# A change to a kernel

A Trainium2 kernel in raw Bass. Each change is traced through the code before it is run; then its result is given, and at the end why.

## The inputs

From the reference program:

~~~python
kernel_name = 'mk_metaformer_d1_conv_nchw256_0f2dba'
_drawn_inputs = setup_inputs
def setup_inputs(seed: int = 0):
    np.random.seed(seed)
    _w = jnp.asarray
    def _rec_inputs():
        import jax
        import jax.numpy as jnp
        _gk = jax.random.key(seed)
        x = -0.0009896 + 1 * jax.random.normal(jax.random.fold_in(_gk, 1), (2, 256, 56, 56), jnp.float32)
        return x
    x = _rec_inputs()
    def _L0_conv_setup():
        import jax, jax.numpy as jnp
        import numpy as np
        K = 7
        NH = 8
        def _window_start(L, k):
            i = jnp.arange(L)
            return jnp.clip(i - k // 2, 0, L - k)
        key = jax.random.key(seed)
        ks = jax.random.split(key, 5)
        B, C, H, W = (2, 256, 56, 56)
        return {'x': jax.random.normal(ks[0], (B, C, H, W), dtype=jnp.float32), 'w_qkv': jax.random.normal(ks[1], (3 * C, C), dtype=jnp.float32) * 0.02, 'b_qkv': jnp.zeros((3 * C,), dtype=jnp.float32), 'rpb': jax.random.normal(ks[2], (NH, 2 * K - 1, 2 * K - 1), dtype=jnp.float32) * 0.02, 'w_proj': jax.random.normal(ks[3], (C, C), dtype=jnp.float32) * 0.02, 'b_proj': jnp.zeros((C,), dtype=jnp.float32)}
    _L0_conv_all = _L0_conv_setup()
    _L0_conv_in = {k: v for k, v in _L0_conv_all.items() if k in ('w_qkv', 'b_qkv', 'rpb', 'w_proj', 'b_proj', )}
    del _L0_conv_all
    def _L0_ffn_setup():
        import jax, jax.numpy as jnp
        import numpy as np
        TOP_K = 2
        key = jax.random.key(seed)
        ks = jax.random.split(key, 4)
        B, L, D, H, E = (8, 4096, 256, 1024, 8)
        s = 0.02
        return {'x': jax.random.normal(ks[0], (B, L, D), jnp.float32), 'Wg': jax.random.normal(ks[1], (D, E), jnp.float32) * s, 'bg': jnp.zeros((E,), jnp.float32), 'W1': jax.random.normal(ks[2], (E, D, H), jnp.float32) * s, 'b1': jnp.zeros((E, H), jnp.float32), 'W2': jax.random.normal(ks[3], (E, H, D), jnp.float32) * s, 'b2': jnp.zeros((E, D), jnp.float32)}
    _L0_ffn_all = _L0_ffn_setup()
    _L0_ffn_in = {k: v for k, v in _L0_ffn_all.items() if k in ('Wg', 'bg', 'W1', 'b1', 'W2', 'b2', )}
    del _L0_ffn_all
    return {
        "x": x,
        "L0_conv_w_qkv": _L0_conv_in["w_qkv"],
        "L0_conv_b_qkv": _L0_conv_in["b_qkv"],
        "L0_conv_rpb": _L0_conv_in["rpb"],
        "L0_conv_w_proj": _L0_conv_in["w_proj"],
        "L0_conv_b_proj": _L0_conv_in["b_proj"],
        "L0_ffn_Wg": _L0_ffn_in["Wg"],
        "L0_ffn_bg": _L0_ffn_in["bg"],
        "L0_ffn_W1": _L0_ffn_in["W1"],
        "L0_ffn_b1": _L0_ffn_in["b1"],
        "L0_ffn_W2": _L0_ffn_in["W2"],
        "L0_ffn_b2": _L0_ffn_in["b2"],
    }
def setup_inputs(seed=0):
    import zlib
    import numpy as np
    out = dict(_drawn_inputs(seed))
    spreads = {'L0_conv_b_qkv': (0.0, 0.1),
     'L0_conv_b_proj': (0.0, 0.1),
     'L0_ffn_bg': (0.0, 0.1),
     'L0_ffn_b1': (0.0, 0.307),
     'L0_ffn_b2': (0.0, 0.1)}
    factors = {'L0_conv_w_qkv': 3.096, 'L0_conv_rpb': 28.237}
    for name, (base, spread) in spreads.items():
        noise = np.random.default_rng([zlib.crc32(name.encode()), seed]).standard_normal(out[name].shape)
        drawn = base * np.exp(spread * noise) if base else spread * noise
        out[name] = jnp.asarray(drawn.astype(out[name].dtype))
    for name, factor in factors.items():
        out[name] = (out[name] * factor).astype(out[name].dtype)
    return out
~~~

## The kernel

This version passes the check below. Parts that the changes do not touch are left out, as marked.

~~~python
import math
import concourse.bass as bass
from concourse import mybir
from contextlib import ExitStack
F32 = mybir.dt.float32
F16 = mybir.dt.float16
BF16 = mybir.dt.bfloat16
I32 = mybir.dt.int32
U32 = mybir.dt.uint32
ALU = mybir.AluOpType
ACT = mybir.ActivationFunctionType
AX = mybir.AxisListType
B, C, H, W = 2, 256, 56, 56
TOKENS = B * H * W
KC = C // 128
NH, HD, WIN = 8, 32, 7
HALF = WIN // 2
QR, QC = 8, 8
TQ = QR * QC
QT = 112
HP = NH // 2
VW = 4 * HD + 2
VROW = HP * VW
KR, KCOL = QR + WIN - 1, QC + WIN - 1
KEYS = KR * KCOL
BANDS = H // QR
COLS = W // QC
BAND = QR * W
GROUPS = TOKENS // BAND
TPG = BAND // QT
TILES = TOKENS // QT
# ... lines 32 to 35 left out
BIAS_R, BIAS_C = KR + HALF * 2, KCOL + HALF * 2
PAD_R, PAD_C = BIAS_R + QR - 1, BIAS_C + QC - 1
RPB = 2 * WIN - 1
E, FH = 8, 1024
HC = FH // 128
ST = 256
# ... lines 42 to 51 left out
LAST_G = TOKENS // 128 - GPS * (STEPS_C - 1)
WSCALE = 64.0
EW = KC * FH
WCH = EW // 2
MAXT = (TOKENS + ST - 1) // ST
def row_offset(r):
# ... lines 58 to 67 stand in the diff
        def sem(name):
            return c.enter_context(nc.semaphore(name))
        id_a = sb("a_ident", [128, 128], F32)
        w_f = sb("a_w", [128, KC, 3 * C], F32)
# ... lines 72 to 78 stand in the diff
        st6 = sb("a_st6", [QT, 2, TPG, 6], F32)
        st2 = sb("a_st2", [QT, 2, TPG, 2], F32)
        sd = sb("a_sd", [QT, 2, TPG], F32)
        rs = sb("a_rs", [QT, 2, TPG], F32)
        xt_hi = sb("a_xt_hi", [128, 2, KC, BAND], F16)
# ... lines 84 to 90 stand in the diff
        ps_t = c.enter_context(nc.psum_tensor("a_ps_t", [128, KC, 512], F32))
        ps_q = c.enter_context(nc.psum_tensor("a_ps_q", [128, 4, 512], F32))
        ps_v = c.enter_context(nc.psum_tensor("a_ps_v", [128, 2, 512], F32))
        consts = sem("a_consts")
# ... lines 95 to 101 stand in the diff
        var_ok = sem("a_var_ok")
        sd_ok = sem("a_sd_ok")
        xn_ok = sem("a_xn_ok")
        t_ok = sem("a_t_ok")
        hi_ok = sem("a_hi_ok")
        xt_ok = sem("a_xt_ok")
        q_ok = sem("a_q_ok")
# ... lines 109 to 119 stand in the diff
        stored_hi = [sem(f"a_stored_hi{i}") for i in range(2)]
        stored_lo = [sem(f"a_stored_lo{i}") for i in range(2)]
# ... lines 122 to 131 stand in the diff
            @block.sync
            def _(sp):
                def load(s, tok):
                    sp.dma_start(xg[:, s], x[bass.ds(tok, BAND), :].rearrange("(t p) c -> p t c", p=QT)
                                 ).then_inc(x_in[s], 16)
                def load_w1(s, e):
                    sp.dma_start(w1_in[:, s], w1[:, bass.ds(e, 1), s * WCH:(s + 1) * WCH
                                                 ].rearrange("p a n -> p (a n)")).then_inc(w1_ld[s], 16)
                def step(s, tok, e, left):
                    if left >= 1:
                        sp.wait_ge(x_used, s + 1)
                    if left >= 3:
                        load(1 - s, tok + 3 * BAND)
                    sp.wait_ge(w1_free, s + 1)
# ... lines 146 to 148 left out
                    sp.dma_start(qk_hi[:, :, bass.ds(tok, BAND)], o_hi[:, s]).then_inc(stored_hi[s], 16)
                    sp.dma_start(qk_lo[:, :, bass.ds(tok, BAND)], o_lo[:, s]).then_inc(stored_lo[s], 16)
                    sp.wait_ge(v_out, s + 1)
                    sp.dma_start(v_rows[bass.ds(tok, BAND), :].rearrange("(t p) c -> p t c", p=QT),
                                 v_sb[:, s].rearrange("p (t h) d -> p t (h d)", t=TPG)).then_inc(stored_v[s], 16)
                load(0, 0)
# ... lines 155 to 161 stand in the diff
                sp.wait_ge(x_used, 1)
                sp.sem_inc(x_used, -1)
                load(0, 2 * BAND)
                for s in range(2):
                    sp.wait_ge(w1_free, s + 1)
                    load_w1(s, 1)
                sp.sem_inc(w1_free, -2)
                with sp.Fori(0, GROUPS // 2 - 2) as i:
                    for s in range(2):
                        step(s, (2 * i + s) * BAND, i + 2, 3)
                    for q in (x_used, w1_free, qk_out, v_out):
                        sp.sem_inc(q, -2)
                step(0, (GROUPS - 4) * BAND, E - 1, 3)
                step(1, (GROUPS - 3) * BAND, E - 1, 2)
                for q in (x_used, w1_free, qk_out, v_out):
                    sp.sem_inc(q, -2)
                step(0, (GROUPS - 2) * BAND, None, 1)
                step(1, (GROUPS - 1) * BAND, None, 0)
            @block.vector
            def _(dve):
                dve.memset(v_sb[:, :, :, 2 * HD:2 * HD + 2], 1.0)
# ... lines 183 to 189 stand in the diff
                    for t in range(TPG):
                        last = dve.bn_stats(st6[:, s, t, :], xg[:, s, t, :])
                    last.then_inc(stat, 1)
                    dve.wait_ge(stat, 1)
                    for t in range(TPG):
                        last = dve.bn_aggr(st2[:, s, t, :], st6[:, s, t, :])
                    last.then_inc(var_ok, 1)
                def scale(s):
# ... lines 198 to 202 left out
                    for t in range(TPG):
                        last = dve.tensor_scalar(xn[:, s, t, :], xg[:, s, t, :], st2[:, s, t, 0:1], rs[:, s, t:t + 1],
                                                 ALU.subtract, ALU.mult)
                    last.then_inc(xn_ok, 1)
                def low_half(s):
                    dve.wait_ge(hi_ok, 1)
                    dve.sem_inc(hi_ok, -1)
                    dve.tensor_tensor(xt_lo[:, s], ps_t[:, :, 0:BAND], xt_hi[:, s], ALU.subtract).then_inc(xt_ok, 1)
                def step(s, last):
                    if not last:
                        normalise(1 - s)
                    dve.wait_ge(stored_lo[s], 16)
# ... lines 215 to 231 stand in the diff
                            low.then_inc(x_used, 1)
                    low.then_inc(qk_out, 1)
# ... lines 234 to 253 stand in the diff
                dve.tensor_copy(w_hi[:, 1], w_f[:, 1]).then_inc(scaled, 1)
# ... lines 255 to 260 stand in the diff
                step(0, False)
                step(1, True)
                for s in range(2):
                    dve.wait_ge(stored_lo[s], 16)
            @block.scalar
            def _(act):
                for s in range(2):
                    act.sem_inc(stored_hi[s], 16)
                    act.sem_inc(stored_v[s], 16)
                def roots(s):
                    act.wait_ge(var_ok, 1)
                    act.sem_inc(var_ok, -1)
                    act.activation(sd[:, s, :], st2[:, s, :, 1], ACT.Sqrt, bias=eps[:, :]).then_inc(sd_ok, 1)
                def high_half(s):
# ... lines 275 to 284 stand in the diff
                    act.wait_ge(stored_hi[s], 16)
# ... lines 286 to 308 stand in the diff
                step(0, E - 1, False)
                step(1, E - 1, True)
                for s in range(2):
                    act.wait_ge(stored_hi[s], 16)
# ... lines 313 to 327 stand in the diff
                pool.wait_ge(pad_in, 16)
                pool.dma_start(rpb_pad, pad[:, :, :]).then_inc(pad_in, 16)
                pool.wait_ge(pad_in, 32)
# ... lines 331 to 337 stand in the diff
                        pool.dma_start(bias[h * TQ + i * QC:h * TQ + (i + 1) * QC],
                                       rpb_cols[:, h * HP:(h + 1) * HP, QR - 1 - i:QR - 1 - i + BIAS_R, :]
# ... lines 340 to 351 stand in the diff
                pe.wait_ge(ident_in, 16)
                parts = ((w_hi, xt_hi), (w_hi, xt_lo), (w_lo, xt_hi))
                def transposes(s):
                    pe.wait_ge(xn_ok, 1)
                    pe.sem_inc(xn_ok, -1)
                    for k in range(KC):
                        for t in range(TPG):
                            last = pe.transpose(ps_t[:, k, t * QT:(t + 1) * QT], xn[:, s, t, k * 128:(k + 1) * 128],
                                                id_a[0:QT, 0:QT])
                    last.then_inc(t_ok, 1)
                def step(s, last):
# ... lines 363 to 387 stand in the diff
                step(0, False)
                step(1, True)
def stage_b(nc, qk_hi, qk_lo, v_rows, bias, q_mask, k_mask, ident16, attn):
    with ExitStack() as c:
        def sb(name, shape, dt):
            return c.enter_context(nc.sbuf_tensor(name, shape, dt))
        def sem(name):
            return c.enter_context(nc.semaphore(name))
        K2 = 2 * KEYS
        LANES = 2 * TQ
        PVW = 2 * HD + 2
        id_b = sb("b_ident", [128, 128], F16)
        q_st1 = sb("b_q1", [128, 2, HP, 2, BAND], F16)
        q_st2 = sb("b_q2", [96, 2, HP, 2, BAND], F16)
        k_st1 = sb("b_k1", [128, 2, HP, KR * W], F16)
        k_st2 = sb("b_k2", [96, 2, HP, KR * W], F16)
        v_st = sb("b_v", [CK, COLS, 2, VROW], F16)
# ... lines 405 to 408 left out
        inv = sb("b_inv", [LANES, 2, HP], F32)
        o_sb = sb("b_o", [LANES, COLS, HP, HD], F32)
        ps_s = c.enter_context(nc.psum_tensor("b_ps_s", [128, 4, 512], F32))
# ... lines 412 to 416 left out
        v_in = [sem(f"b_v_in{i}") for i in range(COLS)]
# ... lines 418 to 431 left out
        v_free = sem("b_v_free")
        qk_used = sem("b_qk_used")
        stored = [sem(f"b_stored{i}") for i in range(COLS)]
        grid = attn.rearrange("(b h w) c -> b h w c", b=B, h=H)
        v_grid = v_rows.rearrange("(b h w) c -> b h w c", b=B, h=H)
        TP = 2 * COLS
        SPT = HP // 2
        SPS = COLS * SPT
# ... lines 440 to 442 left out
        def earlier(k, lag, first):
            return k - lag if k >= lag else (None if first else k - lag + STEPS)
        def tile_of(j):
            return j // SPT if j is not None and j < STEPS and j % SPT == 0 else None
        with nc.Block() as block:
            @block.sync
            def _(sp):
                sp.dma_start(id_b[:, :], ident16).then_inc(ident_in, 16)
                k_rows = ((k_st1, 0, 0, qk_hi), (k_st1, 32, 0, qk_lo), (k_st1, 64, 1, qk_hi),
                          (k_st1, 96, 1, qk_lo), (k_st2, 0, 0, qk_hi), (k_st2, 32, 1, qk_hi))
                q_rows = ((q_st1, 0, 0, qk_hi), (q_st1, 32, 0, qk_hi), (q_st1, 64, 1, qk_hi),
                          (q_st1, 96, 1, qk_hi), (q_st2, 0, 0, qk_lo), (q_st2, 32, 1, qk_lo))
                def load_k(s, r0, rows):
                    for dst, row, h, src in rows:
                        sp.dma_start(dst[row:row + 32, s, :, :],
                                     src[:, 2 + h, bass.ds(s * H * W + r0 * W, KR * W)].rearrange("(h d) n -> d h n", d=HD)
                                     ).then_inc(band_in[s], 16)
                def load_q(s, r, rows):
                    for dst, row, h, src in rows:
                        sp.dma_start(dst[row:row + 32, s, :, h, :],
                                     src[:, h, bass.ds(s * H * W + r * BAND, BAND)].rearrange("(h d) n -> d h n", d=HD)
                                     ).then_inc(band_in[s], 16)
                def load_mask(s, r):
                    cls = 0 if r == 0 else (2 if r == BANDS - 1 else 1)
                    sp.dma_start(k_st2[64:96, s], k_mask[cls].rearrange("p (a n) -> p a n", a=1
                                                                       ).to_broadcast([32, HP, KR * W])
# ... lines 469 to 483 left out
                def pair(r, r0, r_next, r0_next):
                    for s in range(2):
                        for t in range(COLS):
                            n = s * COLS + t
                            sp.wait_ge(v_free, n + 1)
# ... lines 489 to 498 left out
                    sp.sem_inc(v_free, -TP)
# ... lines 500 to 504 left out
                for s in range(2):
                    sp.dma_start(q_st2[64:96, s].rearrange("p a h n -> p (a h) n"),
                                 q_mask.rearrange("p (a n) -> p a n", a=1).to_broadcast([32, 2 * HP, BAND])
                                 ).then_inc(q_mask_in, 16)
                for t in range(COLS):
# ... lines 510 to 512 left out
                pair(0, 0, 1, QR - HALF)
                with sp.Fori(1, BANDS - 2) as r:
                    pair(r, r * QR - HALF, r + 1, (r + 1) * QR - HALF)
                pair(BANDS - 2, (BANDS - 2) * QR - HALF, BANDS - 1, H - KR)
                pair(BANDS - 1, H - KR, None, None)
            @block.tensor
            def _(pe):
# ... lines 520 to 523 left out
                def scores(j):
                    s, t = j // SPS, j // SPT % COLS
# ... lines 526 to 528 left out
                    for u in range(2):
                        hp = 2 * (j % SPT) + u
                        for rows, q, k in ((128, q_st1, k_st1), (96, q_st2, k_st2)):
                            mm = pe.matmul(ps_s[:, j % 4, u * KEYS:(u + 1) * KEYS],
                                           q[0:rows, s, hp].rearrange("p h (q t) -> p t (h q)", t=COLS)[:, t, :],
# ... lines 534 to 536 left out
                    mm.then_inc(s_ok, 1)
# ... lines 538 to 546 left out
                def values(j, signal=None):
                    n = j // SPT
                    t = n % COLS
# ... lines 550 to 554 left out
                    for u in range(2):
                        hp = 2 * (j % SPT) + u
                        terms = [(m, half, part) for m in range(2) for half, part in ((0, 0), (0, 1), (1, 0))]
                        for i, (m, half, part) in enumerate(terms):
                            width = 2 * HD if part else PVW
                            at = hp * VW + part * PVW
# ... lines 561 to 566 left out
                def pair(first, last):
# ... lines 568 to 571 left out
                    for k in range(STEPS + (V_LAG if last else 0)):
                        tr, va = (earlier(k, lag, first) for lag in (T_LAG, V_LAG))
# ... lines 574 to 589 left out
            def _(dve):
                dve.memset(q_st1[:, :, :, :, :].rearrange("p s a h n -> p (s a h n)").bitcast(F32), 0.0).then_inc(q_clear, 1)
                dve.memset(p16[:, :, :].rearrange("p a n -> p (a n)").bitcast(F32), 0.0).then_inc(clear, 1)
                def bias_and_max(j, u, off):
                    t, hp = j // SPT % COLS, 2 * (j % SPT) + u
                    y, xx = off + WIN - 1, key_col(t) - t * QC + WIN - 1
                    dve.wait_ge(s_ok, j + 1)
                    dve.tensor_tensor_reduce(
                        out=s_sb[:, j % 4, u * KEYS:(u + 1) * KEYS].rearrange("p (r w) -> p r w", w=KCOL),
                        in0=ps_s[:, j % 4, u * KEYS:(u + 1) * KEYS].rearrange("p (r w) -> p r w", w=KCOL),
                        in1=bias[:, hp, y:y + KR, xx:xx + KCOL], scale=-1.0, scalar=3.0e38, op0=ALU.add, op1=ALU.min,
                        accum_out=neg_max[:, j % 4, u:u + 1]).then_inc(m_ok, 1)
                for t in range(COLS):
                    dve.sem_inc(stored[t], 32)
                def pair(off, first, last):
# ... lines 605 to 612 left out
                    def heads(n):
                        return ps_o[:, n % 2, 0:HP * PVW].rearrange("p (a d) -> p a d", d=PVW)
                    def invert(n):
                        take(o_ok)
                        dve.reciprocal(inv[:, n % 2, :], heads(n)[:, :, 2 * HD]).then_inc(norm, 1)
                    def normalise(n):
                        dve.wait_ge(stored[n % COLS], 32)
                        dve.sem_inc(stored[n % COLS], -32)
                        take(norm)
                        for h in range(2):
                            lanes = slice(h * TQ, (h + 1) * TQ)
                            done = dve.tensor_tensor(
                                o_sb[lanes, n % COLS], heads(n)[lanes, :, h * HD:(h + 1) * HD],
                                inv[lanes, n % 2, :].rearrange("p (a b) -> p a b", b=1).to_broadcast([TQ, HP, HD]),
                                ALU.mult)
                        done.then_inc(scaled, 1)
                    def release():
                        take(scaled)
                        dve.sem_inc(o_out, 1)
                        dve.sem_inc(v_free, 1)
                        dve.sem_inc(o_free, 1)
                    for k in range(STEPS + (FREE_LAG + 1 if last else 0)):
                        if k < STEPS:
                            bias_and_max(k, 0, off)
                        if tile_of(earlier(k, FREE_LAG, first)) is not None:
# ... lines 638 to 640 left out
                        n, ca = tile_of(earlier(k, NORM_LAG, first)), earlier(k, CAST_LAG, first)
# ... lines 642 to 654 left out
                for t in range(COLS):
                    dve.wait_ge(stored[t], 32)
            @block.scalar
            def _(act):
                def exponential(j, u):
                    act.wait_ge(m_ok, 2 * j + u + 1)
                    p = s_sb[:, j % 4, u * KEYS:(u + 1) * KEYS]
                    act.activation(p, p, ACT.Exp, bias=neg_max[:, j % 4, u:u + 1], scale=-1.0).then_inc(p_ok, 1)
                def store(r, n):
                    act.wait_ge(o_out, 1)
                    act.sem_inc(o_out, -1)
                    s, t = n // COLS, n % COLS
                    for h in range(2):
                        act.dma_start(grid[s, bass.ds(r * QR, QR), t * QC:(t + 1) * QC, h * 128:(h + 1) * 128],
                                      o_sb[h * TQ:(h + 1) * TQ, t].rearrange("p a d -> p (a d)")
                                      ).then_inc(stored[t], 16)
                def pair(r, first, last):
                    used = 0
                    for k in range(STEPS + (STORE_LAG + 1 if last else 0)):
# ... lines 674 to 676 left out
                        n = tile_of(earlier(k, STORE_LAG, first))
# ... lines 678 to 692 left out
            def _(pool):
                pool.memset(q_st2[:, :, :, :, :].rearrange("p s a h n -> p (s a h n)").bitcast(F32), 0.0).then_inc(q_clear, 1)
                def pair(first, last):
                    used = 0
                    for k in range(STEPS + (CAST_LAG if last else 0)):
                        j = earlier(k, CAST_LAG, first)
                        if j is not None and j < STEPS:
                            used += 1
                            pool.wait_ge(hi_ok, used)
                            pool.tensor_tensor(p16[:, j % 4, K2:2 * K2], s_sb[:, j % 4, :], p16[:, j % 4, 0:K2],
                                               ALU.subtract).then_inc(lo_ok, 1)
# ... lines 704 to 708 left out
def stage_c(nc, x, attn, wproj, bproj, wg, bg, ident, w2, consts, tri, tok_no, tiles, b1, b2, ident16, x1_out, slots_dram,
            spare, carry, w2s, keep):
    with ExitStack() as c:
        def sb(name, shape, dt):
            return c.enter_context(nc.sbuf_tensor(name, shape, dt))
        def sem(name):
            return c.enter_context(nc.semaphore(name))
# ... lines 716 to 718 left out
        b_f = sb("c_b_f", [128, C], F32)
        b_part = sb("c_b_part", [128, C], BF16)
        b_rows = sb("c_b_rows", [128, C], BF16)
        even = sb("c_even", [128, 128], BF16)
# ... lines 723 to 744 left out
        w_in = sb("c_w_in", [128, 2, WCH], F32)
# ... lines 746 to 751 left out
        first = sb("c_first", [1, E + 1], F32)
# ... lines 753 to 814 left out
        with nc.Block() as block:
            @block.sync
            def _(sp):
# ... lines 818 to 821 left out
                def load_w2(p):
                    sp.dma_start(w_in[:, p % 2], w2[:, p // 2, (p % 2) * WCH:(p % 2 + 1) * WCH]).then_inc(w2_ld[p % 2], 16)
# ... lines 824 to 826 left out
                sp.dma_start(b_f[:, :], bproj.to_broadcast([128, C])).then_inc(b_ld, 16)
# ... lines 828 to 830 left out
                sp.dma_start(b_g[:, :], bg.to_broadcast([128, E])).then_inc(k_in, 16)
                sp.dma_start(cf[:, :], consts).then_inc(k_in, 16)
# ... lines 833 to 935 left out
            def _(act):
                act.wait_ge(ready, 1)
                def take_attention(i):
                    act.wait_ge(a_tr, i + 1)
                    n = groups(i) * 128
                    act.copy(at[:, :, 0:n], ps_a[:, :, 0:n]).then_inc(at_ok, 1)
                def roots(i):
                    act.wait_ge(var_ok, i + 1)
                    n = groups(i)
                    act.activation(sd[:, i % 2, 0:n], st2[:, i % 2, 0:n, 1], ACT.Sqrt, bias=eps[:, :]).then_inc(sd_ok, 1)
                def normalise(i):
# ... lines 947 to 949 left out
                    for g in range(groups(i)):
                        last = act.activation(xn[:, i % 2, g, :], x1[:, i % 2, g, :], ACT.Identity,
                                              bias=shift[:, i % 2, g:g + 1], scale=rs[:, i % 2, g:g + 1])
                    last.then_inc(xn_ok, 1)
                def high_half(i):
# ... lines 955 to 958 left out
                    act.copy(xs16[:, i % XS_RING, 0:n, 0:C], xn[:, i % 2, 0:n]).then_inc(hi_ok, 1)
                def take_xn(i):
                    act.wait_ge(x_tr, i + 1)
                    n = groups(i) * 128
                    act.copy(xt[:, :, 0:n], ps_x[:, :, 0:n]).then_inc(xt_ok, 1)
                def high_w2(p):
                    act.wait_ge(w2_ld[p % 2], 16 * (p // 2 + 1))
                    act.activation(w2_part(0, p), w_in[:, p % 2], ACT.Copy, scale=WSCALE).then_inc(w2_hi, 1)
# ... lines 967 to 996 left out
            def _(dve):
                count = [0]
                def link(ins):
                    ins.then_inc(own, 1)
                    count[0] += 1
                    dve.wait_ge(own, count[0])
                def bias_rows():
                    dve.wait_ge(b_ld, 16)
                    dve.memset(b_rows[96:128, :], 0.0)
                    dve.memset(even[:, :], 1.0 / 32)
                    dve.memset(eps[:, :], 1e-5)
                    dve.memset(hot[:, :, :, :].rearrange("p s b e -> p (s b e)").bitcast(F32), 0.0)
                    for n in range(3):
                        link(dve.tensor_copy(b_part[:, :], b_f[:, :]))
                        dve.tensor_copy(b_rows[32 * n:32 * n + 32, :], b_part[32 * n:32 * n + 32, :])
                        if n < 2:
                            link(dve.tensor_tensor(b_f[:, :], b_f[:, :], b_part[:, :], ALU.subtract))
                    dve.wait_ge(k_in, 80)
                    dve.tensor_copy(carry[:, :], base).then_inc(ready, 1)
                def residual(i):
# ... lines 1017 to 1022 left out
                    if n == GPS:
                        dve.tensor_tensor(x1[:, s].rearrange("p (b g) c -> p b (g c)", b=2), ps_p[:, :, :],
                                          x_sb[:, s].rearrange("p (b g) c -> p b (g c)", b=2), ALU.add).then_inc(add_ok, 1)
                    else:
                        dve.tensor_tensor(x1[:, s, 0, :], ps_p[:, 0, 0:C], x_sb[:, s, 0, :], ALU.add).then_inc(add_ok, 1)
# ... lines 1028 to 1060 left out
                def place(i):
# ... lines 1062 to 1066 left out
                    dve.tensor_tensor(carry[:, :], ps_r[:, n * E:(n + 1) * E], carry[:, :], ALU.add).then_inc(pos_ok, 1)
# ... lines 1068 to 1102 left out
                bias_rows()
# ... lines 1104 to 1117 left out
def tables():
    import numpy as np
    p = np.arange(128)[:, None]
    route = [np.arange(E)[None] + 0 * p, CAP * np.arange(E)[None] + 0 * p]
    tiles = [CAP * np.arange(E + 1), np.arange(NT), ST * np.arange(MAXT)]
    tri = np.zeros((128, 2, 128), np.float32)
    tri[:, 0, :] = p < np.arange(128)[None]
    tri[:, 1, :] = 1
    spare = np.zeros((ST, ROW), np.int32)
    spare[:, TAIL] = TOKENS + np.arange(ST)
    tok_no = 128 * np.arange(STEPS_C * GPS)[None] + p
    return (np.concatenate(route, 1).astype(np.float32), np.concatenate(tiles)[None].astype(np.float32), tri,
            spare, tok_no.astype(np.int32))
C_CONSTS = 2 * E
T_CONSTS = E + 1 + NT + MAXT
def stage_e(nc, slots_dram, out, w1s, w2s, keep):
    with ExitStack() as c:
        def sb(name, shape, dt):
            return c.enter_context(nc.sbuf_tensor(name, shape, dt))
        def sem(name):
            return c.enter_context(nc.semaphore(name))
# ... lines 1139 to 1154 left out
        ps_h = c.enter_context(nc.psum_tensor("e_ps_h", [128, 4, 512], F32))
        ps_y = c.enter_context(nc.psum_tensor("e_ps_y", [128, 2, 512], F32))
# ... lines 1157 to 1175 left out
        with nc.Block() as block:
# ... lines 1177 to 1190 left out
            def _(pool):
                def weigh(j):
                    pool.wait_ge(gap_ok, 1)
                    pool.sem_inc(gap_ok, -1)
                    pool.tensor_tensor(ex[:, :], gap[:, j, :, 0], gap[:, j, :, 1], ALU.add).then_inc(sum_ok, 1)
# ... lines 1196 to 1200 left out
                    pool.tensor_scalar(ex[:, :], ex[:, :], 1.0, None, ALU.add).then_inc(sum_ok, 1)
# ... lines 1202 to 1206 left out
                def send(j, n):
# ... lines 1208 to 1213 left out
                    for h in range(2):
                        last = pool.tensor_scalar(y_sb[:, s, h, :], y_f[:, s, h, :], gate[:, j, h:h + 1], None, ALU.mult)
# ... lines 1216 to 1219 left out
                    for h in range(2):
                        pool.indirect_dma_start(out=out, out_offset=bass.IndirectOffsetOnAxis(
                            ap=xg[:, j, h, TAIL:TAIL + 1], axis=0), in_=y_sb[:, s, h, :], in_offset=None,
                            compute_op=ALU.add).then_inc(y_done, 16)
# ... lines 1224 to 1242 left out
            def _(pe):
# ... lines 1244 to 1251 left out
                def up(m, e, first):
# ... lines 1253 to 1255 left out
                    for hc in range(HC):
                        if not first or hc >= 4:
                            pe.wait_ge(gs_ok, hc - 3 + (0 if first else HC))
                        n = 0
                        for k in range(KC):
                            for w, p in ((0, 0), (0, 1), (1, 0)):
                                a = k * FH + hc * 128
                                mm = pe.matmul(ps_h[:, hc % 4, 0:ST],
                                               w1s[:, bass.ds(e, 1), w, a:a + 128].rearrange("p a n -> p (a n)"),
                                               xt[:, s, :, 2 * p + k, :], start=n == 0, stop=n == 3 * KC - 1)
                                n += 1
                        mm.then_inc(h_ok, 1)
                    if not first:
                        pe.sem_inc(gs_ok, -HC)
                def down(m, e):
                    s = m % 2
                    for h in range(2):
                        n = 0
                        for hc in range(HC):
                            for g, w in ((g_hi, 0), (g_hi, 1), (g_lo, 0)):
                                a = hc * C
                                mm = pe.matmul(ps_y[:, s, h * C:(h + 1) * C], g[:, s, hc, h * 128:(h + 1) * 128],
# ... lines 1278 to 1280 left out
                    mm.then_inc(y_ok, 1)
# ... lines 1282 to 1301 left out
            def _(act):
                with act.Fori(0, NT // 2) as i:
                    for j in range(2):
                        e = act.value_load(tile_expert[0:1, bass.ds(2 * i + j, 1)], min_val=0, max_val=E - 1)
                        for hc in range(HC):
                            act.wait_ge(h_ok, j * HC + hc + 1)
                            act.activation(gf[:, hc % 4, :], ps_h[:, hc % 4, 0:ST], ACT.Gelu,
                                           bias=b1_sb[:, bass.ds(e * HC + hc, 1)], scale=1.0 / WSCALE).then_inc(g_ok, 1)
                    act.sem_inc(h_ok, -2 * HC)
            @block.vector
            def _(dve):
                def take_x(m, n):
# ... lines 1314 to 1319 left out
                    for h in range(2):
                        last = dve.tensor_scalar(gap[:, j, h, :], xg_f[:, j, h, TAIL + 1 + E:TAIL + 3 + E],
                                                 xg_f[:, j, h, bass.ds(e + (TAIL + 1), 1)], 80.0, ALU.subtract, ALU.min)
                    last.then_inc(gap_ok, 1)
                def split(s):
                    for hc in range(HC):
# ... lines 1326 to 1328 left out
                        dve.tensor_tensor(g_lo[:, s, hc, :], gf[:, hc % 4, :], g_hi[:, s, hc, :], ALU.subtract
# ... lines 1330 to 1332 left out
                def take_y(j, n, begins):
# ... lines 1334 to 1340 left out
                    dve.scalar_tensor_tensor(y_f[:, s], ps_y[:, s, :].rearrange("p (h c) -> p h c", h=2),
                                             1.0 / WSCALE, b2_sb[:, bass.ds(e, 1), :].to_broadcast([128, 2, C]),
                                             ALU.mult, ALU.add).then_inc(yf_ok, 1)
# ... lines 1344 to 1364 left out
def masks():
    import numpy as np
    q = np.zeros((32, QR, W), np.float16)
    for i in range(QR):
        q[i, i, :] = 1
    for w in range(W):
        q[QR + w % MODC, :, w] = 1
    k = np.full((3, 32, KR, W), NEG, np.float16)
    for cls, r in enumerate((0, 1, BANDS - 1)):
        r0 = QR * r + row_offset(r)
        for i in range(QR):
            s = min(max(QR * r + i - HALF, 0), H - WIN) - r0
            k[cls, i, s:s + WIN, :] = 0
    for w in range(W):
        a, b = col_windows(w)
        k[:, QR + w % MODC, :, a:b] = 0
    return q.reshape(32, QR, COLS, QC).transpose(0, 1, 3, 2).reshape(32, BAND), k.reshape(3, 32, KR * W)
def program(nc, t, out):
    def scratch(name, shape, dt):
        return nc.dram_tensor(name, shape, dt, kind="Internal").ap()
    qk_hi = scratch("qk_hi", [128, 4, TOKENS], F16)
    qk_lo = scratch("qk_lo", [128, 4, TOKENS], F16)
    v_rows = scratch("v_rows", [TOKENS, VROW], F16)
    rpb_pad = scratch("rpb_pad", [NH, PAD_R, PAD_C], F32)
    rpb_cols = scratch("rpb_cols", [QC, NH, PAD_R, BIAS_C], F32)
    attn = scratch("attn", [TOKENS, C], F32)
    slots = scratch("slots", [ROWS, ROW], I32)
# ... lines 1392 to 1398 stand in the diff
        carry = c.enter_context(nc.sbuf_tensor("carry", [128, E], F32))
        keep = {n: c.enter_context(nc.sbuf_tensor(f"keep_{n}", shape, dt)) for n, shape, dt in (
            ("id", [128, 128], F16), ("b1", [128, E * HC], F32), ("b2", [128, E, C], F32),
            ("tile_expert", [1, NT], I32), ("row_no", [1, NT], I32))}
        stage_c(nc, t["x"], attn, t["wproj"], t["bproj"], t["wg"], t["bg"], t["ident"], t["w2"], t["route"], t["tri"],
                t["tok_no"], t["tiles"], t["b1"], t["b2"], t["ident16"], out, slots, t["spare"], carry, w2s, keep)
        stage_e(nc, slots, out, w1s, w2s, keep)
def kernel(**inputs):
    import ml_dtypes
    import numpy as np
    import concourse.bacc as bacc
    from concourse.bass_utils import run_bass_kernel_spmd as run
    q_mask, k_mask = masks()
    paired = 2 * C + np.arange(C).reshape(2, HP, HD).transpose(1, 0, 2).reshape(-1)
    order = np.concatenate([np.arange(2 * C), paired])
    route, tiles, tri, spare, tok_no = tables()
    arrays = {
# ... lines 1416 to 1422 stand in the diff
        "wg": inputs["L0_ffn_Wg"].reshape(KC, 128, E).transpose(1, 0, 2),
        "bg": inputs["L0_ffn_bg"].reshape(1, E),
        "w1": inputs["L0_ffn_W1"].reshape(E, KC, 128, FH).transpose(2, 0, 1, 3).reshape(128, E, EW),
        "b1": inputs["L0_ffn_b1"].reshape(E * HC, 128).T,
        "w2": inputs["L0_ffn_W2"].reshape(E, HC, 128, C).transpose(2, 0, 1, 3).reshape(128, E, EW),
        "b2": inputs["L0_ffn_b2"].reshape(1, E * C),
        "ident": np.eye(128, dtype=np.float32),
        "ident16": np.eye(128, dtype=np.float16),
# ... lines 1431 to 1438 left out
    arrays = {f"in_{n}": np.ascontiguousarray(a) for n, a in arrays.items()}
# ... lines 1440 to 1445 left out
    return np.ascontiguousarray(np.transpose(got[:TOKENS].reshape(B, H, W, C), (0, 3, 1, 2)))
~~~

## The check

Each version is built for the chip and then run in the instruction-level simulator with its race detector on. The run must end, and the outputs must be finite and agree with the reference within bounds. A version can fail by a data race, a semaphore race, a deadlock, NaN or inf, wrong values, a read of memory that it has not written, or a refusal by the build. The simulator fills memory that was never written with NaN and refuses most reads of bytes that still belong to an earlier tile.

## Change 1, to the kernel above

~~~diff
--- before.py
+++ after.py
@@ -58,10 +58,7 @@
     return 0 if r == 0 else (-2 * HALF if r == BANDS - 1 else -HALF)
 def key_col(t):
     return min(max(QC * t - HALF, 0), W - KCOL)
-def split_on_act(act, w_in, hi):
-    act.activation(hi, w_in, ACT.Copy, scale=WSCALE)
-    return act.activation(w_in, w_in, ACT.Copy, scale=WSCALE)
-def stage_a(nc, x, wqkv, bqk, bv, rpb, w1, ident, rpb_pad, rpb_cols, qk_hi, qk_lo, v_rows, bias, w1s):
+def stage_a(nc, x, wqkv, bqk, brow, rpb, w1, ident, rpb_pad, rpb_cols, qk_hi, qk_lo, v_rows, bias, w1s):
     with ExitStack() as c:
         def sb(name, shape, dt):
             return c.enter_context(nc.sbuf_tensor(name, shape, dt))
@@ -72,7 +69,10 @@
         w_hi = sb("a_w_hi", [128, KC, 3 * C], F16)
         w_lo = sb("a_w_lo", [128, KC, 3 * C], F16)
         b_qk = sb("a_b_qk", [128, 4], F32)
-        b_v = sb("a_b_v", [QT, C], F32)
+        b_f = sb("a_b_f", [128, 2 * C], F32)
+        b_part = sb("a_b_part", [128, 2 * C], BF16)
+        b_rows = sb("a_b_rows", [128, 2 * C], BF16)
+        even = sb("a_even", [128, BAND], BF16)
         eps = sb("a_eps", [QT, 1], F32)
         xg = sb("a_x", [QT, 2, TPG, C], F32)
         xn = sb("a_xn", [QT, 2, TPG, C], F32)
@@ -84,7 +84,6 @@
         xt_lo = sb("a_xt_lo", [128, 2, KC, BAND], F16)
         o_hi = sb("a_o_hi", [128, 2, 4, BAND], F16)
         o_lo = sb("a_o_lo", [128, 2, 4, BAND], F16)
-        v_f = sb("a_v_f", [QT, 2, TPG, C], F32)
         v_sb = sb("a_v", [QT, 2, TPG * HP, VW], F16)
         w1_in = sb("a_w1_in", [128, 2, WCH], F32)
         pad = sb("a_pad", [NH, PAD_R, PAD_C], F32)
@@ -95,7 +94,6 @@
         ident_in = sem("a_ident_in")
         scaled = sem("a_scaled")
         w_ok = sem("a_w_ok")
-        b_ok = sem("a_b_ok")
         x_in = [sem(f"a_x_in{i}") for i in range(2)]
         x_used = sem("a_x_used")
         stat = sem("a_stat")
@@ -109,11 +107,11 @@
         qh_ok = sem("a_qh_ok")
         qk_out = sem("a_qk_out")
         v_ok = sem("a_v_ok")
-        v_read = sem("a_v_read")
-        vf_ok = sem("a_vf_ok")
         vh_ok = sem("a_vh_ok")
+        v_free = sem("a_v_free")
         v_out = sem("a_v_out")
-        v_used = sem("a_v_used")
+        b_step = sem("a_b_step")
+        even_ok = sem("a_even_ok")
         w1_ld = [sem(f"a_w1_ld{i}") for i in range(2)]
         w1_hi = sem("a_w1_hi")
         w1_free = sem("a_w1_free")
@@ -122,10 +120,14 @@
         stored_v = [sem(f"a_stored_v{i}") for i in range(2)]
         pad_step = sem("a_pad_step")
         pad_in = sem("a_pad_in")
-        def by_row(t2):
-            return t2.rearrange("p (r t w) -> p r t w", r=QR, t=COLS)
-        def by_tile(buf, s, m):
-            return buf[:, s, m, :].rearrange("p (r w t) -> p r t w", r=QR, t=COLS) if m < 2 else by_row(buf[:, s, m, :])
+        def chunk(ps, m):
+            return ps[:, m, 0:BAND].rearrange("p (r t w) -> p r w t", r=QR, t=COLS) if m < 2 else ps[:, m, 0:BAND]
+        def kept(buf, s, m):
+            return buf[:, s, m, :].rearrange("p (r w t) -> p r w t", r=QR, t=COLS) if m < 2 else buf[:, s, m, :]
+        def v_part(s, b, n):
+            return v_sb[:, s, 2 * b * HP:2 * (b + 1) * HP, n * (2 * HD + 2):n * (2 * HD + 2) + 2 * HD]
+        def v_sum(b):
+            return ps_v[0:QT, b, :].rearrange("p (a d) -> p a d", d=2 * HD)
         def w1_part(n, e, s):
             return w1s[:, bass.ds(e, 1), n, s * WCH:(s + 1) * WCH].rearrange("p a n -> p (a n)")
         with nc.Block() as block:
@@ -155,7 +157,7 @@
                 sp.dma_start(id_a[:, :], ident).then_inc(ident_in, 16)
                 sp.dma_start(w_f[:, :, :], wqkv).then_inc(consts, 16)
                 sp.dma_start(b_qk[:, :], bqk).then_inc(consts, 16)
-                sp.dma_start(b_v[:, :], bv.to_broadcast([QT, C])).then_inc(consts, 16)
+                sp.dma_start(b_f[:, :], brow.to_broadcast([128, 2 * C])).then_inc(consts, 16)
                 load(1, BAND)
                 for s in range(2):
                     load_w1(s, 0)
@@ -183,7 +185,7 @@
                 dve.memset(eps[:, :], 1e-6)
                 dve.sem_inc(stored_lo[0], 16)
                 dve.sem_inc(stored_lo[1], 16)
-                dve.sem_inc(v_used, 2)
+                dve.sem_inc(v_free, 2)
                 def normalise(s):
                     dve.wait_ge(x_in[s], 16)
                     dve.sem_inc(x_in[s], -16)
@@ -215,17 +217,11 @@
                     dve.sem_inc(stored_lo[s], -16)
                     for m in range(4):
                         dve.wait_ge(qh_ok, m + 1)
-                        b = b_qk[:, m:m + 1]
                         if m < 2:
-                            for t in range(COLS):
-                                low = dve.scalar_tensor_tensor(
-                                    by_tile(o_lo, s, m)[:, :, t, :],
-                                    by_row(ps_q[:, m, 0:BAND])[:, :, t, :], b,
-                                    by_tile(o_hi, s, m)[:, :, t, :],
-                                    ALU.add, ALU.subtract)
+                            low = dve.tensor_tensor(kept(o_lo, s, m), chunk(ps_q, m), kept(o_hi, s, m), ALU.subtract)
                         else:
-                            low = dve.scalar_tensor_tensor(o_lo[:, s, m, :], ps_q[:, m, 0:BAND], b, o_hi[:, s, m, :],
-                                                           ALU.add, ALU.subtract)
+                            low = dve.scalar_tensor_tensor(kept(o_lo, s, m), chunk(ps_q, m), b_qk[:, m:m + 1],
+                                                           kept(o_hi, s, m), ALU.add, ALU.subtract)
                         if m == 0 and not last:
                             scale(1 - s)
                         if m == 1 and not last:
@@ -234,20 +230,28 @@
                     dve.sem_inc(qh_ok, -4)
                     if not last:
                         low_half(1 - s)
-                    dve.wait_ge(v_used, 1)
-                    dve.sem_inc(v_used, -1)
-                    for t in range(0, TPG, 2):
-                        dve.wait_ge(v_ok, t // 2 + 1)
-                        add = dve.tensor_tensor(v_f[:, s, t:t + 2, :],
-                                                ps_v[0:QT, t // 2, :].rearrange("p (t c) -> p t c", t=2),
-                                                b_v[:, :].rearrange("p (a c) -> p a c", a=1).to_broadcast([QT, 2, C]),
-                                                ALU.add)
-                        add.then_inc(vf_ok if t else v_read, 1)
-                    dve.sem_inc(v_ok, -2)
+                    for b in range(2):
+                        dve.wait_ge(vh_ok, b + 1)
+                        low = dve.tensor_tensor(v_part(s, b, 1), v_sum(b), v_part(s, b, 0), ALU.subtract)
+                        low.then_inc(v_out if b else v_free, 1)
+                    dve.sem_inc(vh_ok, -2)
+                    dve.sem_inc(v_free, 1)
+                def link(ins, n):
+                    ins.then_inc(b_step, 1)
+                    dve.wait_ge(b_step, n)
+                def bias_rows():
+                    link(dve.tensor_scalar(b_f[:, 0:C], b_f[:, 0:C], HD ** -0.5, None, ALU.mult), 1)
+                    dve.memset(b_rows[96:128, :], 0.0)
+                    dve.memset(even[:, :], 1.0 / 32)
+                    for n in range(3):
+                        link(dve.tensor_copy(b_part[:, :], b_f[:, :]), 2 * n + 2)
+                        last = dve.tensor_copy(b_rows[32 * n:32 * n + 32, :], b_part[32 * n:32 * n + 32, :])
+                        if n < 2:
+                            link(dve.tensor_tensor(b_f[:, :], b_f[:, :], b_part[:, :], ALU.subtract), 2 * n + 3)
+                    last.then_inc(even_ok, 1)
                 normalise(0)
                 dve.wait_ge(consts, 48)
                 dve.tensor_scalar(w_f[:, :, 0:C], w_f[:, :, 0:C], HD ** -0.5, None, ALU.mult).then_inc(scaled, 1)
-                dve.tensor_scalar(b_qk[:, 0:2], b_qk[:, 0:2], HD ** -0.5, None, ALU.mult).then_inc(b_ok, 1)
                 scale(0)
                 dve.wait_ge(scaled, 1)
                 dve.tensor_copy(w_hi[:, 0], w_f[:, 0]).then_inc(x_used, 1)
@@ -255,6 +259,7 @@
                 dve.wait_ge(scaled, 2)
                 dve.tensor_tensor(w_lo[:, :, :], w_f[:, :, :], w_hi[:, :, :], ALU.subtract).then_inc(w_ok, 1)
                 low_half(0)
+                bias_rows()
                 with dve.Fori(0, GROUPS // 2 - 1):
                     for s in range(2):
                         step(s, False)
@@ -275,10 +280,12 @@
                     act.wait_ge(t_ok, 1)
                     act.sem_inc(t_ok, -1)
                     act.copy(xt_hi[:, s], ps_t[:, :, 0:BAND]).then_inc(hi_ok, 1)
-                def split_w1(s, e):
+                def w1_high(s, e):
                     act.wait_ge(w1_ld[s], 16)
                     act.sem_inc(w1_ld[s], -16)
-                    split_on_act(act, w1_in[:, s], w1_part(0, e, s)).then_inc(w1_hi, 1)
+                    act.activation(w1_part(0, e, s), w1_in[:, s], ACT.Copy, scale=WSCALE)
+                def w1_scaled(s):
+                    act.activation(w1_in[:, s], w1_in[:, s], ACT.Copy, scale=WSCALE).then_inc(w1_hi, 1)
                 def step(s, e, last):
                     if not last:
                         roots(1 - s)
@@ -286,23 +293,28 @@
                     act.sem_inc(stored_hi[s], -16)
                     for m in range(4):
                         act.wait_ge(q_ok, m + 1)
-                        act.activation(by_tile(o_hi, s, m), by_row(ps_q[:, m, 0:BAND]), ACT.Identity,
-                                       bias=b_qk[:, m:m + 1]).then_inc(qh_ok, 1)
+                        if m < 2:
+                            act.copy(kept(o_hi, s, m), chunk(ps_q, m)).then_inc(qh_ok, 1)
+                        else:
+                            act.activation(kept(o_hi, s, m), chunk(ps_q, m), ACT.Identity,
+                                           bias=b_qk[:, m:m + 1]).then_inc(qh_ok, 1)
                     act.sem_inc(q_ok, -4)
                     if not last:
                         high_half(1 - s)
-                    split_w1(s, e)
+                    w1_high(s, e)
                     act.wait_ge(stored_v[s], 16)
                     act.sem_inc(stored_v[s], -16)
-                    act.wait_ge(vf_ok, 1)
-                    act.sem_inc(vf_ok, -1)
-                    act.copy(v_sb[:, s, :, 0:2 * HD], v_f[:, s].rearrange("p t (h d) -> p (t h) d", h=HP)
-                             ).then_inc(vh_ok, 1)
+                    for b in range(2):
+                        act.wait_ge(v_ok, b + 1)
+                        act.copy(v_part(s, b, 0), v_sum(b)).then_inc(vh_ok, 1)
+                    act.sem_inc(v_ok, -2)
+                    w1_scaled(s)
                 roots(0)
                 high_half(0)
                 for s in range(2):
-                    split_w1(s, 0)
-                act.wait_ge(b_ok, 1)
+                    w1_high(s, 0)
+                    w1_scaled(s)
+                act.wait_ge(consts, 48)
                 with act.Fori(0, GROUPS // 2 - 1) as i:
                     for s in range(2):
                         step(s, i + 1, False)
@@ -313,15 +325,10 @@
                     act.wait_ge(stored_v[s], 16)
             @block.gpsimd
             def _(pool):
-                def split_w1(s, e, first):
+                def split_w1(s, e):
                     pool.wait_ge(w1_hi, 1)
                     pool.sem_inc(w1_hi, -1)
-                    for a, b in ((0, 128), (128, WCH)):
-                        low = pool.tensor_tensor(w1_part(1, e, s)[:, a:b], w1_in[:, s, a:b], w1_part(0, e, s)[:, a:b],
-                                                 ALU.subtract)
-                        if a == 0 and not first:
-                            low.then_inc(v_used, 1)
-                    low.then_inc(w1_free, 1)
+                    pool.tensor_tensor(w1_part(1, e, s), w1_in[:, s], w1_part(0, e, s), ALU.subtract).then_inc(w1_free, 1)
                 pool.memset(pad[:, :, :], 0.0).then_inc(pad_step, 1)
                 pool.wait_ge(pad_step, 1)
                 pool.dma_start(pad[:, QR - 1:QR - 1 + RPB, QC - 1:QC - 1 + RPB], rpb).then_inc(pad_in, 16)
@@ -331,7 +338,7 @@
                 for j in range(QC):
                     pool.dma_start(rpb_cols[j], rpb_pad[:, :, QC - 1 - j:QC - 1 - j + BIAS_C]).then_inc(pad_in, 16)
                 for s in range(2):
-                    split_w1(s, 0, True)
+                    split_w1(s, 0)
                 pool.wait_ge(pad_in, 32 + 16 * QC)
                 for i in range(QR):
                     for h in range(2):
@@ -340,12 +347,7 @@
                                        ).then_inc(pad_in, 16)
                 with pool.Fori(0, GROUPS // 2) as i:
                     for s in range(2):
-                        pool.wait_ge(vh_ok, 1)
-                        pool.sem_inc(vh_ok, -1)
-                        pool.tensor_tensor(v_sb[:, s, :, 2 * HD + 2:VW],
-                                           v_f[:, s].rearrange("p t (h d) -> p (t h) d", h=HP),
-                                           v_sb[:, s, :, 0:2 * HD], ALU.subtract).then_inc(v_out, 1)
-                        split_w1(s, i + 1, False)
+                        split_w1(s, i + 1)
                 pool.wait_ge(pad_in, 32 + 16 * QC + 32 * QR)
             @block.tensor
             def _(pe):
@@ -363,25 +365,30 @@
                     pe.wait_ge(xt_ok, 1)
                     pe.sem_inc(xt_ok, -1)
                     for m in range(4):
+                        if m < 2:
+                            pe.matmul(ps_q[:, m, 0:BAND], b_rows[:, m * 128:(m + 1) * 128], even[:, :], start=True, stop=False)
                         for n in range(3 * KC):
                             (w, xx), k = parts[n % 3], n // 3
                             mm = pe.matmul(ps_q[:, m, 0:BAND], w[:, k, m * 128:(m + 1) * 128], xx[:, s, k, :],
-                                           start=n == 0, stop=n == 3 * KC - 1)
+                                           start=n == 0 and m >= 2, stop=n == 3 * KC - 1)
                         mm.then_inc(q_ok, 1)
                     if not last:
                         transposes(1 - s)
                     for t in range(TPG):
-                        if last and t % 2 == 0:
-                            pe.wait_ge(v_read, GROUPS - 1 + t // 2)
+                        out = ps_v[0:QT, t // 2, (t % 2) * C:(t % 2 + 1) * C]
+                        if t % 2 == 0:
+                            pe.wait_ge(v_free, t // 2 + 1)
+                        pe.matmul(out, even[:, 0:QT], b_rows[:, C:2 * C], start=True, stop=False)
                         for n in range(3 * KC):
                             (w, xx), k = parts[n % 3], n // 3
-                            mm = pe.matmul(ps_v[0:QT, t // 2, (t % 2) * C:(t % 2 + 1) * C],
-                                           xx[:, s, k, t * QT:(t + 1) * QT], w[:, k, 2 * C:3 * C],
-                                           start=n == 0, stop=n == 3 * KC - 1)
+                            mm = pe.matmul(out, xx[:, s, k, t * QT:(t + 1) * QT], w[:, k, 2 * C:3 * C],
+                                           start=False, stop=n == 3 * KC - 1)
                         if t % 2:
                             mm.then_inc(v_ok, 1)
+                    pe.sem_inc(v_free, -2)
                 transposes(0)
                 pe.wait_ge(w_ok, 1)
+                pe.wait_ge(even_ok, 1)
                 with pe.Fori(0, GROUPS // 2 - 1):
                     for s in range(2):
                         step(s, False)
@@ -1392,7 +1399,7 @@
     with ExitStack() as c:
         w1s = c.enter_context(nc.sbuf_tensor("w1s", [128, E, 2, EW], F16))
         with nc.sbuf_tensor("bias", [2 * TQ, HP, BIAS_R, BIAS_C], F32) as bias:
-            stage_a(nc, t["x"], t["wqkv"], t["bqk"], t["bv"], t["rpb"], t["w1"], t["ident"], rpb_pad, rpb_cols,
+            stage_a(nc, t["x"], t["wqkv"], t["bqk"], t["brow"], t["rpb"], t["w1"], t["ident"], rpb_pad, rpb_cols,
                     qk_hi, qk_lo, v_rows, bias, w1s)
             stage_b(nc, qk_hi, qk_lo, v_rows, bias, t["q_mask"], t["k_mask"], t["ident16"], attn)
         w2s = c.enter_context(nc.sbuf_tensor("w2s", [128, E, 2, EW], F16))
@@ -1416,7 +1423,7 @@
         "x": np.transpose(inputs["x"], (0, 2, 3, 1)).reshape(TOKENS, C),
         "wqkv": inputs["L0_conv_w_qkv"][order].T.reshape(KC, 128, 3 * C).transpose(1, 0, 2),
         "bqk": inputs["L0_conv_b_qkv"][:2 * C].reshape(4, 128).T,
-        "bv": inputs["L0_conv_b_qkv"][order][2 * C:].reshape(1, C),
+        "brow": np.concatenate([inputs["L0_conv_b_qkv"][:C], inputs["L0_conv_b_qkv"][order][2 * C:]]).reshape(1, 2 * C),
         "rpb": inputs["L0_conv_rpb"],
         "wproj": inputs["L0_conv_w_proj"].T.reshape(KC, 128, C).transpose(1, 0, 2),
         "bproj": inputs["L0_conv_b_proj"].reshape(1, C),
~~~

### Trace

1. Hunks, in order.
- `split_on_act` removed; `bv` becomes `brow`.
- `b_v` replaced by `b_f`, `b_part`, `b_rows`, `even`; `v_f` removed.
- Semaphores `b_ok`, `v_read`, `vf_ok`, `v_used` removed; `v_free`, `b_step`, `even_ok` added.
- Views `chunk`, `kept`, `v_part`, `v_sum`.
- SP loads `b_f` on `consts`.
- DVE seeds `v_free` with 2.
- DVE q low half becomes one `tensor_tensor`.
- DVE reads `ps_v` into `v_part(s, b, 1)`, signals `v_free`/`v_out`; `bias_rows` defined.
- Scaling of `b_qk[:, 0:2]` removed; `bias_rows()` called after `low_half(0)`.
- ACT: `w1_high`/`w1_scaled`, plain copy for q, reads `ps_v`, waits on `consts`.
- Pool: one subtract per split, v work and `v_used` gone.
- PE: bias matmuls into `ps_q`, `ps_v`; waits on `v_free`, `even_ok`.
- Host builds `brow` [1, 512].

2. Space. Removed 1024 + 8192 B per partition; added 2048 + 1024 + 1024 + 896 = 4992 B. Stage A shrinks, with one semaphore fewer.

3. Shapes. BAND = 448, TPG = 4, HP = 4, VW = 130, GROUPS = 14. `v_part(s, b, n)` takes rows 8b:8b+8 and columns 0:64 or 66:130; `v_sum(b)` is [112, 8, 64], two token tiles of four head pairs. They match, and the ones at 64:66 stay intact. `chunk` reads (r, t, w) as r w t and `kept` stores (r, w, t), the layout that `by_tile` produced. Each new DVE op has one PSUM input and writes fp16 to SBUF; Pool touches no PSUM.

4. Is `b_rows` fully written before PE reads it? `consts` still gets three DMAs, 48, and `dve.wait_ge(consts, 48)` precedes `bias_rows()`. The links count 1, then 2, 3, 4, 5, 6, one per increment, and each read of `b_f` or `b_part` follows the link on its writer. Rows 0:96 come from three copies, rows 96:128 from the memset. `even_ok` rides on the last copy, behind both memsets on DVE's in-order queue, and `pe.wait_ge(even_ok, 1)` stands before the loop. No cycle: `low_half(0)` needs only `transposes(0)`, issued ahead of that wait.

5. Values. For q, `out[p, n]` = sum over k of `b_rows[k, 128m + p]`/32 = high + middle + low part of the scaled bias. For v the same sum runs over columns 256:512, in `order`. k keeps the unscaled `b_qk[:, 2:4]`, loaded under `act.wait_ge(consts, 48)`. Each group opens with one `start=True`. In `ps_v` bank 0, t = 1 starts after the t = 0 group has ended; the Trainium skill ("PSUM — Partial Sum Buffer") states that a first matmul clears the bits and leaves the data, so columns 0:256 survive.

6. `ps_q`. The bias matmul stands after `pe.wait_ge(xt_ok, 1)`. `xt_ok` comes from `low_half(1 - s)`, queued behind the four DVE reads of `ps_q`, which follow ACT's through `qh_ok`. The banks are free by then.

7. w1 split. `w1_high` reads `w1_in[:, s]` and `w1_scaled` rewrites it later on ACT's FIFO; `w1_hi` is attached to the later op, so Pool sees both results. The reload waits for `w1_free` from Pool's subtract. The removed `vh_ok` wait and `v_used` signal guarded `v_f` only, which is gone. Experts run 0, then 1 to 7, on both engines.

8. `v_sb`. ACT writes after `stored_v[s]`; DVE writes after `vh_ok` ≥ b + 1, hence after the same store. `v_out` rides on b = 1, behind b = 0 and both ACT copies. ACT and DVE read bank b in turn through `vh_ok`, so within one group they never share a bank. `v_ok` and `vh_ok` each gain 2 and lose 2 per step, with one producer each.

9. `v_free`, the lines. DVE: `low.then_inc(v_out if b else v_free, 1)`, then `dve.sem_inc(vh_ok, -2)` and `dve.sem_inc(v_free, 1)`. PE: `pe.wait_ge(v_free, t // 2 + 1)` at t = 0 and t = 2, then `pe.sem_inc(v_free, -2)`. The count balances: 2 at the start, −2 and +2 per step, so no deadlock. Only the first increment is tied to a completion. The second is a bare semaphore op with no wait between it and the b = 1 `tensor_tensor`. The PSUM page of the Trainium skill warns that a sequencer-side increment needs only the dispatch of earlier instructions and is no completion signal. `release()` in stage B puts `take(scaled)` before its bare increments; this code has no such line.

10. Does another chain cover it in groups 0 to 12? Group 0 uses the seeded 2, which precedes `w_ok`. In group 1, PE runs `transposes(0)` before the v matmuls, and that waits on `xn_ok` from `scale(0)` in DVE's step 1, queued behind both `ps_v` reads and the bare increment of step 0. Both increments therefore precede the wait, and both banks are free. Group 6 and group 12 have `last` false and follow the same chain.

11. Group 13, `step(1, True)`. `transposes` is skipped. PE's only other wait is `xt_ok`, which DVE raises in step 12 before its `ps_v` reads. The removed line `pe.wait_ge(v_read, GROUPS - 1 + t // 2)` covered this case: its threshold 14 at t = 2 required the completion of a step 13 read, behind all of step 12. Now, net of step 12's −2, the wait at t = 0 needs one increment. It can be the completion of the b = 0 subtract or the bare increment. Is the bare one ordered after that completion? It follows `wait_ge(vh_ok, 2)`, which speaks of ACT's copies, and the dispatch of b = 1; neither says that b = 0 has finished. Two unordered increments can meet `v_free` ≥ 1, and only one of them frees bank 0.

12. Group 13, t = 2. `v_free` ≥ 2 needs both increments: b = 0 complete and b = 1 dispatched. Nothing shows b = 1 complete. The bias matmul with `start=True` then writes `ps_v` bank 1, partitions 0:112, unordered against DVE's step 12 read of `v_sum(1)`. That is a write-after-read and a bank conflict.

13. Weighing. The build, shapes, values and counts hold. Both faults come from `dve.sem_inc(v_free, 1)` and both surface in the last group. The missing order is in the code on every schedule, even if the timing leaves the numbers right. PE meets the ambiguous wait `v_free` ≥ 1 at t = 0 before it writes bank 1 at t = 2, so the semaphore race ranks first and the data race on `ps_v` bank 1 second. The forecast is a failure by semaphore race on `v_free`, with the data race as the close alternative.

Verdict before the run: it fails with a semaphore race (chance of passing: 17 in 100).

### Result

The version failed with a semaphore race.

~~~text
SemaphoreRace: PE (I-862) waits for semaphore $119 a_v_free >= 1, which can be met by DVE (I-349) (incremented it to 1) and also by DVE (I-353) (incremented it to 2): on hardware the wait may pass after either.
~~~

## Trying a fix

Step 11 found it: PE's `a_v_free` >= 1 wait (I-862) can be met by the b = 0 subtract's completion (I-349, to 1) or the bare `dve.sem_inc(v_free, 1)` (I-353, to 2). Step 12's unproved b = 1 read needs the same missing completion wait.

~~~diff
--- before.py
+++ after.py
@@ -110,4 +110,5 @@
         vh_ok = sem("a_vh_ok")
         v_free = sem("a_v_free")
+        v_low = sem("a_v_low")
         v_out = sem("a_v_out")
         b_step = sem("a_b_step")
@@ -234,7 +235,10 @@
                         dve.wait_ge(vh_ok, b + 1)
                         low = dve.tensor_tensor(v_part(s, b, 1), v_sum(b), v_part(s, b, 0), ALU.subtract)
-                        low.then_inc(v_out if b else v_free, 1)
+                        low.then_inc(v_low if b else v_free, 1)
                     dve.sem_inc(vh_ok, -2)
+                    dve.wait_ge(v_low, 1)
+                    dve.sem_inc(v_low, -1)
                     dve.sem_inc(v_free, 1)
+                    dve.sem_inc(v_out, 1)
                 def link(ins, n):
                     ins.then_inc(b_step, 1)
~~~

The wait on `v_low` puts the bare increments behind both subtracts, so `v_free` >= 1 means bank 0 is read and >= 2 means bank 1 is read. `v_out` still rises once per step. `v_low` gains and loses 1 inside DVE, so no cycle arises, and the semaphore total returns to that of the passing version. The main risk is a second fault hidden behind the first, such as wrong values. Chance of passing: 86 in 100.

The patched version passed the check.

The pass confirms that both increments of `v_free` now stand behind completed reads; it tests no hunk alone, and the patched version was not run on a chip. It cures the fault. DVE now waits for its own b = 1 subtract in every step, though step 10 shows that groups 0 to 12 were already ordered; for `v_free`, only the last group needed the wait.

## Why change 1 failed

The message names one wait that either of two increments can meet. An increment that a wait for at least a count did not count is safe when it is ordered after the wait, or after the increments that the wait counted. In the last group the bare increment is ordered neither after PE's wait nor after the completion of the b = 0 subtract. Before the change, `pe.wait_ge(v_read, GROUPS - 1 + t // 2)` protected the last group through counts tied to completed reads.

A chip is exposed too (not run). The Trainium skill ("PSUM — Partial Sum Buffer") states that two engines accessing one bank and quadrant at the same time raise a collision error, and that the reads can return wrong data. PE could write a `ps_v` bank that DVE is still reading, if timing allows.

The trace in hindsight. Steps 9 and 11 decided it.

Step 3, "Each new DVE op has one PSUM input and writes fp16", is false for `bias_rows`, whose ops touch SBUF only and write fp32 or bf16. Step 7, "guarded `v_f` only", is false: Pool's `vh_ok` wait also guarded its read of ACT's `v_sb[:, s, :, 0:2 * HD]`.

Step 9's comparison with `take(scaled)` rests on a left-out definition. The result settles step 13's ranking. Step 12's race on bank 1 was not reported; the patched version lacks it, through `dve.wait_ge(v_low, 1)`.

To carry over. When a change frees a PSUM buffer with a bare `sem_inc`, check that a wait on the readers' completion or an explicit drain stands before it, or that another wait of the writer already orders those reads. Check also that every increment which the writer's wait did not count, but which could meet it in place of a counted one, is ordered before or after that wait, or after the increments that it counted. Check the peeled last step separately, since it may skip the wait that orders the other steps.
